# A change to a kernel

A Trainium2 kernel in Tile for eight cores. Each change is traced through the code before it is run; then its result is given, and at the end why.

## The inputs

From the reference program:

~~~python
kernel_name = 'mk_vit_tower_d1_tok_img1024_r4_a5fa00'
~~~

The reference program's inputs, by name, type and shape, before any split over the cores:

~~~text
x: bfloat16 [32, 3, 96, 96]
L0_tok_W: bfloat16 [256, 768]
L0_tok_b: bfloat16 [256]
L0_tok_pos_embd: bfloat16 [1, 36, 256]
L0_attn_wq: bfloat16 [1024, 256]
L0_attn_wk: bfloat16 [256, 256]
L0_attn_wv: bfloat16 [256, 256]
L0_attn_wo: bfloat16 [256, 1024]
L0_attn_q_norm_w: bfloat16 [64]
L0_attn_k_norm_w: bfloat16 [64]
L0_ffn_w_q: bfloat16 [256, 2048]
L0_ffn_bn_gamma: bfloat16 [2048]
L0_ffn_bn_beta: bfloat16 [2048]
L0_ffn_keys: bfloat16 [8, 64, 2, 128]
L0_ffn_down_embed: bfloat16 [4096, 256]
L0_ffn_up_embed: bfloat16 [4096, 256]
~~~

## The kernel

This version passes the check below.

~~~python
import concourse.bass as bass
import concourse.tile as tile
from concourse import mybir
F32 = mybir.dt.float32
BF = mybir.dt.bfloat16
U32 = mybir.dt.uint32
I32 = mybir.dt.int32
ALU = mybir.AluOpType
ACT = mybir.ActivationFunctionType
AX = mybir.AxisListType
def input_shard_spec():
    return {"x": (("core_a", "core_b", "hbm"), None, None, None)}
def kernel(tc, ins, outs):
    nc = tc.nc
    out = outs[0]
    ins = {k: v[tuple(slice(None) for _ in v.shape)] for k, v in ins.items()}
    out = out[:, :, :]
    with (
        tc.sbuf_pool(name="cst", bufs=1) as cst,
        tc.sbuf_pool(name="wrk", bufs=1) as wrk,
        tc.psum_pool(name="ps", bufs=5) as ps,
        tc.psum_pool(name="pt", bufs=2) as pt,
        tc.psum_pool(name="pw", bufs=1) as pw,
    ):
        def mm():
            return ps.tile([128, 512], F32, name="mm")
        def trp():
            return pt.tile([128, 8, 128], BF, name="tr")
        wz = cst.tile([128, 512], BF, name="wz")
        nc.vector.memset(wz[:], 0.0)
        wps = pw.tile([128, 512], F32, name="wps")
        def warm(n, cols=512):
            for _ in range(n):
                nc.tensor.matmul(wps[0:64, 0:cols], lhsT=wz[:, 0:64], rhs=wz[:, 0:cols], start=True, stop=True, skip_group_check=True)
        def fill(x, n, cols=512):
            with tc.issue_after(x.ins):
                warm(n, cols)
        warm(9)
        xs = cst.tile([128, 4, 6, 96], BF, name="xs")
        wt = cst.tile([128, 1792], BF, name="wt")
        nc.vector.memset(xs[32:64], 0.0)
        nc.vector.memset(wt[:, 1536:1792], 0.0)
        posb = cst.tile([72, 256], BF, name="posb")
        bb = cst.tile([72, 256], BF, name="bb")
        wqT = cst.tile([128, 2, 1024], BF, name="wqT")
        wkT = cst.tile([128, 2, 256], BF, name="wkT")
        wvT = cst.tile([128, 2, 256], BF, name="wvT")
        woT = cst.tile([128, 8, 256], BF, name="woT")
        kT = cst.tile([128, 2, 512], BF, name="kT")
        dT = cst.tile([128, 2, 4096], BF, name="dT")
        wfq = cst.tile([128, 2, 2048], BF, name="wfq")
        up = cst.tile([128, 32, 256], BF, name="up")
        gb = cst.tile([34, 128], BF, name="gb")
        ident = cst.tile([128, 128], BF, name="ident")
        nc.gpsimd.memset(ident[:], 1.0)
        nc.gpsimd.affine_select(out=ident[:], in_=ident[:], compare_op=ALU.is_equal, fill=0.0,
                                base=0, pattern=[[-1, 128]], channel_multiplier=1)
        nc.sync.dma_start(out=wt[:, 0:1536].rearrange("p (c k) -> p c k", c=2), in_=ins["L0_tok_W"].rearrange("(c p) k -> p c k", p=128))
        x = ins["x"]
        for b in range(4):
            for c in range(3):
                src = x[b, c].rearrange("(hp py) w -> py hp w", py=16)
                (nc.sync if b < 2 else nc.gpsimd).dma_start(out=xs[16 * c:16 * c + 16, b], in_=src)
        pe = ins["L0_tok_pos_embd"][0]
        nc.sync.dma_start(out=posb[0:36], in_=pe)
        nc.sync.dma_start(out=posb[36:72], in_=pe)
        nc.sync.dma_start(out=bb[:], in_=ins["L0_tok_b"].unsqueeze(0).to_broadcast([72, 256]))
        nc.sync.dma_start_transpose(out=wkT[:], in_=ins["L0_attn_wk"])
        nc.sync.dma_start_transpose(out=wqT[:], in_=ins["L0_attn_wq"])
        nc.sync.dma_start_transpose(out=wvT[:], in_=ins["L0_attn_wv"])
        nc.sync.dma_start_transpose(out=woT[:], in_=ins["L0_attn_wo"])
        nc.sync.dma_start_transpose(out=kT[:], in_=ins["L0_ffn_keys"].rearrange("h k p d -> (h k) (p d)"))
        nc.gpsimd.dma_start(out=gb[0:16], in_=ins["L0_ffn_bn_gamma"].rearrange("(c p) -> c p", p=128))
        nc.gpsimd.dma_start(out=gb[16:32], in_=ins["L0_ffn_bn_beta"].rearrange("(c p) -> c p", p=128))
        for i, nm in enumerate(("L0_attn_q_norm_w", "L0_attn_k_norm_w")):
            nc.gpsimd.dma_start(out=gb[32 + i:33 + i].rearrange("o (r d) -> o r d", r=2),
                                in_=ins[nm].unsqueeze(0).unsqueeze(1).to_broadcast([1, 2, 64]))
        bone1 = cst.tile([128, 128], BF, name="bone1")
        nc.gpsimd.memset(bone1[:], 0.0)
        nc.gpsimd.memset(bone1[0:64, 0:64], 1.0)
        nc.gpsimd.memset(bone1[64:128, 64:128], 1.0)
        epsq = cst.tile([128, 1], F32, name="epsq")
        nc.vector.memset(epsq[:], 0.01)
        epsl = cst.tile([128, 1], F32, name="epsl")
        nc.vector.memset(epsl[:], 1e-5)
        one = cst.tile([128, 1], F32, name="one")
        nc.vector.memset(one[:], 1.0)
        nc.scalar.preload_act_table_set("natural_log_exp_and_others")
        ev_i = [0]
        def evac(dst, src):
            ev_i[0] += 1
            if ev_i[0] % 2:
                nc.vector.tensor_copy(out=dst, in_=src)
            else:
                nc.scalar.copy(out=dst, in_=src)
        wT = cst.tile([128, 8, 256], BF, name="wT")
        for qt in range(2):
            t = trp()
            for j in range(4):
                for eh in range(2):
                    for ph in range(2):
                        o = 768 * eh + 8 * ph + 4 * qt + j
                        lm = nc.tensor.transpose(t[64 * ph:64 * ph + 64, 2 * j + eh, :], wt[:, o:o + 1009:16], ident[:])
            for k in range(2):
                evac(wT[:, 4 * qt + 2 * k:4 * qt + 2 * k + 2, :].rearrange("p a (b c) -> p (a b) c", b=2), t[:, 4 * k:4 * k + 4])
        fill(lm, 6)
        xf = xs[:].rearrange("p b h w -> p (b h w)")
        for tt in range(2):
            n = 1152 - (8 if tt else 0)
            nc.vector.tensor_copy(out=xf[64:128, 1152 * tt:1152 * tt + n], in_=xf[0:64, 1152 * tt + 8:1152 * tt + 8 + n])
        pb = wrk.tile([72, 256], F32, name="pb")
        nc.gpsimd.tensor_tensor(out=pb[:], in0=posb[:], in1=bb[:], op=ALU.add)
        h1 = wrk.tile([72, 2, 256], F32, name="h1")
        for tt in range(2):
            hp_ = mm()
            for px in range(8):
                lhs = xs[:].rearrange("p b hp (wp x) -> p (b hp) wp x", x=16)[:, 12 * tt:12 * tt + 12, :, px]
                lm = nc.tensor.matmul(hp_[0:72, 0:256], lhsT=lhs, rhs=wT[:, px, :], start=(px == 0), stop=(px == 7))
            nc.vector.tensor_tensor(out=h1[:, tt], in0=hp_[0:72, 0:256], in1=pb[:], op=ALU.add)
        fill(lm, 10)
        xnp = wrk.tile([128, 2, 4, 64], BF, name="xnp")
        nc.vector.memset(xnp[:], 0.0)
        qz = wrk.tile([128, 8, 4, 64], BF, name="qz")
        nc.vector.memset(qz[:], 0.0)
        kbd = wrk.tile([128, 2, 4, 2, 36], BF, name="kbd")
        nc.vector.memset(kbd[:], 0.0)
        vbd = wrk.tile([128, 4, 2, 2, 64], BF, name="vbd")
        nc.vector.memset(vbd[:], 0.0)
        pz = wrk.tile([128, 2, 16, 64], BF, name="pz")
        nc.vector.memset(pz[:], 0.0)
        rel = cst.tile([128, 36], F32, name="rel")
        for a in range(2):
            r = rel[64 * a:64 * a + 64]
            nc.gpsimd.iota(r, pattern=[[1, 36]], base=0, channel_multiplier=-1,
                           allow_small_or_imprecise_dtypes=True)
            nc.gpsimd.affine_select(out=r, in_=r, compare_op=ALU.is_ge, fill=-1e30,
                                    base=0, pattern=[[-1, 36]], channel_multiplier=1)
            nc.gpsimd.affine_select(out=r, in_=r, compare_op=ALU.is_ge, fill=-1e30,
                                    base=16, pattern=[[1, 36]], channel_multiplier=-1)
        bias = cst.tile([128, 16, 36], BF, name="bias")
        for h in range(16):
            nc.gpsimd.tensor_scalar(out=bias[:, h, :], in0=rel[:], scalar1=float(2.0 ** (-0.5 * (h + 1))),
                                    scalar2=None, op0=ALU.mult)
        iok = cst.tile([128, 64], U32, name="iok")
        nc.gpsimd.iota(iok[:].bitcast(I32), pattern=[[1, 64]], base=0, channel_multiplier=0)
        nc.gpsimd.dma_start(out=wfq[:], in_=ins["L0_ffn_w_q"].rearrange("(c p) k -> p c k", p=128))
        nc.sync.dma_start_transpose(out=dT[:], in_=ins["L0_ffn_down_embed"])
        nc.sync.dma_start(out=up[:], in_=ins["L0_ffn_up_embed"].rearrange("(u v) d -> u v d", v=32))
        hmask = cst.tile([128, 8], BF, name="hmask")
        nc.gpsimd.memset(hmask[:], 1.0)
        nc.gpsimd.affine_select(out=hmask[:], in_=hmask[:], compare_op=ALU.is_ge, fill=0.0,
                                base=0, pattern=[[-16, 8]], channel_multiplier=1)
        nc.gpsimd.affine_select(out=hmask[:], in_=hmask[:], compare_op=ALU.is_ge, fill=0.0,
                                base=15, pattern=[[16, 8]], channel_multiplier=-1)
        selr = cst.tile([128, 16], BF, name="selr")
        nc.vector.tensor_reduce(out=selr[:], in_=ident[:].rearrange("p (h t) -> p t h", t=16), axis=AX.X, op=ALU.max)
        def layernorm(src, dst, nm, tt):
            st = wrk.tile([72, 6], F32, name=nm + "st%d" % tt)
            mv = wrk.tile([72, 2], F32, name=nm + "mv%d" % tt)
            rs = wrk.tile([72, 1], F32, name=nm + "rs%d" % tt)
            nc.vector.bn_stats(out=st[:], in_=src[:, tt, :])
            nc.vector.bn_aggr(out=mv[:], in_=st[:])
            nc.scalar.activation(out=rs[:], in_=mv[:, 1:2], func=ACT.Ln, bias=epsl[0:72])
            nc.scalar.activation(out=rs[:], in_=rs[:], func=ACT.Exp, scale=-0.5)
            nc.vector.tensor_scalar(out=dst[:, tt, :], in0=src[:, tt, :], scalar1=mv[:, 0:1],
                                    scalar2=rs[:], op0=ALU.subtract, op1=ALU.mult)
        NS = 12
        io8 = cst.tile([128, 8, 72], BF, name="io8")
        nc.gpsimd.iota(io8[:], pattern=[[1, 8], [0, 72]], base=0, channel_multiplier=0, allow_small_or_imprecise_dtypes=True)
        io16 = cst.tile([128, 16, 72], BF, name="io16")
        nc.gpsimd.iota(io16[:], pattern=[[1, 16], [0, 72]], base=0, channel_multiplier=0, allow_small_or_imprecise_dtypes=True)
        iov = cst.tile([128, 64, NS], BF, name="iov")
        for a in range(2):
            li = nc.gpsimd.iota(iov[64 * a:64 * a + 64], pattern=[[1, 64], [0, NS]], base=-32 * a, channel_multiplier=0,
                           allow_small_or_imprecise_dtypes=True)
        sta = wrk.tile([128, 8, 32], F32, name="sta")
        with tc.issue_after(li.ins):
            nc.gpsimd.memset(sta[:], 0.0)
        xn = wrk.tile([72, 2, 256], BF, name="xn")
        for tt in range(2):
            layernorm(h1, xn, "l1", tt)
            t = trp()
            for kt in range(2):
                nc.tensor.transpose(t[:, kt, 0:72], xn[:, tt, 128 * kt:128 * kt + 128], ident[0:72, 0:72])
            nc.vector.tensor_copy(out=xnp[:, :, 2 * tt:2 * tt + 2, 0:36],
                                  in_=t[:, 0:2, 0:72].rearrange("p k (h q) -> p k h q", h=2))
        gbT = cst.tile([128, 34], F32, name="gbT")
        t = trp()
        nc.tensor.transpose(t[:, 0, 0:34], gb[:], ident[0:34, 0:34])
        nc.vector.tensor_copy(out=gbT[:], in_=t[:, 0, 0:34])
        ksc = cst.tile([128, 1], F32, name="ksc")
        nc.vector.scalar_tensor_tensor(out=ksc[:], in0=gbT[:, 32:33], scalar=0.125, in1=gbT[:, 33:34],
                                       op0=ALU.mult, op1=ALU.mult)
        xr = [xnp[:, kt, :, 0:36] for kt in range(2)]
        ssel = cst.tile([128, 200], BF, name="ssel")
        nc.vector.memset(ssel[:], 0.0)
        nc.vector.memset(ssel[0:64, 0:199:22], 1.0 / 64)
        nc.vector.memset(ssel[64:128, 1:200:22], 1.0 / 64)
        bsel = cst.tile([20, 20, 64], BF, name="bsel")
        nc.scalar.copy(out=bsel[:], in_=ident[0:20, 0:20].unsqueeze(2).to_broadcast([20, 20, 64]))
        bself = bsel[:].rearrange("m c d -> m (c d)")
        qs = wrk.tile([128, 10, 144], BF, name="qs")
        sqs = wrk.tile([128, 10, 144], BF, name="sqs")
        rsn = wrk.tile([20, 2, 144], F32, name="rsn")
        rsb_ = wrk.tile([20, 2, 144], BF, name="rsb")
        lm_ = [None]
        def proj(c0, n):
            qp = mm()
            for i in range(n):
                for kt in range(2):
                    lm = nc.tensor.matmul(qp[:, 144 * i:144 * i + 144], lhsT=(wqT if c0 < 8 else wkT)[:, kt, 128 * (c0 % 8 + i):128 * (c0 % 8 + i) + 128],
                                     rhs=xr[kt], start=(kt == 0), stop=(kt == 1))
            nc.scalar.copy(out=qs[:, c0:c0 + n].rearrange("p c t -> p (c t)"), in_=qp[:, 0:144 * n])
            nc.vector.tensor_tensor(out=sqs[:, c0:c0 + n], in0=qs[:, c0:c0 + n], in1=qs[:, c0:c0 + n], op=ALU.mult)
        def norms(half, cs):
            sp = mm()
            for i, c in enumerate(cs):
                lm_[0] = nc.tensor.matmul(sp[0:20, 0:144], lhsT=ssel[:, 20 * c:20 * c + 20], rhs=sqs[:, c], start=(i == 0), stop=(i == len(cs) - 1))
            fill(lm_[0], 4, 256)
            nc.scalar.activation(out=rsn[:, half], in_=sp[0:20, 0:144], func=ACT.Ln, bias=epsq[0:20])
            nc.scalar.activation(out=rsb_[:, half], in_=rsn[:, half], func=ACT.Exp, scale=-0.5)
        def bcast(half, c0, n):
            rp = mm()
            for i in range(n):
                nc.tensor.matmul(rp[:, 144 * i:144 * i + 144], lhsT=bself[:, 128 * (c0 + i):128 * (c0 + i) + 128], rhs=rsb_[:, half],
                                 start=True, stop=True, skip_group_check=True)
            return rp
        def qscale(half, c0, n):
            rp = bcast(half, c0, n)
            nc.vector.tensor_tensor(out=qz[:, c0:c0 + n, :, 0:36].rearrange("p c i q -> p (c i) q"),
                                    in0=qs[:, c0:c0 + n, :].rearrange("p c (i q) -> p (c i) q", q=36),
                                    in1=rp[:, 0:144 * n].rearrange("p (c q) -> p c q", q=36), op=ALU.mult)
        proj(8, 2)
        proj(0, 2)
        proj(2, 2)
        norms(0, [8, 9, 0, 1, 2, 3])
        proj(4, 2)
        proj(6, 2)
        rp = bcast(0, 8, 2)
        for par in range(2):
            sl = slice(64 * par, 64 * par + 64)
            nc.vector.scalar_tensor_tensor(
                out=kbd[sl, :, :, par, :].rearrange("p c i q -> p (c i) q"),
                in0=qs[sl, 8:10].rearrange("p c (i q) -> p (c i) q", q=36), scalar=ksc[sl, 0:1],
                in1=rp[sl, 0:288].rearrange("p (c q) -> p c q", q=36), op0=ALU.mult, op1=ALU.mult)
        qscale(0, 0, 2)
        qscale(0, 2, 2)
        norms(1, [4, 5, 6, 7])
        qscale(1, 4, 2)
        qscale(1, 6, 2)
        vp = mm()
        vpv = vp[:].rearrange("p (i j d) -> p i j d", i=4, j=2)
        for i in range(4):
            for par in range(2):
                for kt in range(2):
                    wv = wvT[:, kt, :].rearrange("p (j g d) -> p g j d", j=2, g=2)[:, par]
                    nc.tensor.matmul(vpv[64 * par:64 * par + 64, i], lhsT=xnp[:, kt, i, :], rhs=wv,
                                     start=(kt == 0), stop=(kt == 1))
        for par in range(2):
            sl = slice(64 * par, 64 * par + 64)
            evac(vbd[sl, :, :, par, :], vpv[sl])
        nmx = wrk.tile([128, 4, 8], F32, name="nmx")
        oT = wrk.tile([128, 8, 144], BF, name="oT")
        scp = {}
        def scores(g):
            b, hh = g // 2, g % 2
            sp = mm()
            nc.tensor.matmul(sp[:, 0:288], lhsT=ident[:], rhs=bias[:, 8 * hh:8 * hh + 8, :].rearrange("p h k -> p (h k)"),
                             start=True, stop=False, skip_group_check=True)
            for cc in range(4):
                c = 4 * hh + cc
                for a in range(2):
                    i = 2 * b + a
                    lm_[0] = nc.tensor.matmul(sp[64 * a:64 * a + 64, 72 * cc:72 * cc + 72], lhsT=qz[:, c, i, :],
                                     rhs=kbd[:, c % 2, i].rearrange("p h k -> p (h k)"),
                                     start=False, stop=True, skip_group_check=True)
            scp[g] = sp
            fill(lm_[0], 3, 128)
        def front(g):
            b, hh = g // 2, g % 2
            sv = scp[g][:, 0:288].rearrange("p (h k) -> p h k", k=36)
            nc.vector.tensor_reduce(out=nmx[:, g], in_=sv, axis=AX.X, op=ALU.max)
            sh = wrk.tile([128, 8, 36], F32, name="sh", bufs=2)
            nc.vector.tensor_tensor(out=sh[:], in0=sv, in1=nmx[:, g].unsqueeze(2).to_broadcast([128, 8, 36]), op=ALU.subtract)
            nc.scalar.activation(out=pz[:, b, 8 * hh:8 * hh + 8, 0:36], in_=sh[:], func=ACT.Exp)
        def back(g):
            b, hh = g // 2, g % 2
            t = trp()
            for cc in range(4):
                c = 4 * hh + cc
                nc.tensor.transpose(t[:, cc, :], pz[:, b, 2 * c:2 * c + 2, :].rearrange("p h k -> p (h k)"), ident[:])
            tv = t[:, 0:4].rearrange("p c (a q) -> p c a q", a=2)[:, :, :, 0:36]
            ptt = wrk.tile([128, 4, 2, 36], BF, name="ptt", bufs=2)
            nc.vector.tensor_copy(out=ptt[:], in_=tv)
            op = mm()
            o_ = op[:, 0:288].rearrange("p (cc j a q) -> p j cc a q", cc=2, j=2, a=2)
            dn_ = mm()
            nc.tensor.matmul(dn_[:, 0:288], lhsT=bone1[:], rhs=ptt[:].rearrange("p c a q -> p (c a q)"), start=True, stop=True)
            for j in range(2):
                for a in range(2):
                    lm_[0] = nc.tensor.matmul(o_[:, j, :, a, :], lhsT=vbd[:, 2 * b + a, j].rearrange("p h d -> p (h d)"),
                                     rhs=ptt[:].rearrange("p (cc j) a q -> p j cc a q", j=2)[:, j, :, a, :],
                                     start=True, stop=True, skip_group_check=True)
            fill(lm_[0], 3, 128)
            rc = wrk.tile([128, 288], F32, name="rc", bufs=2)
            nc.scalar.activation(out=rc[:], in_=dn_[:, 0:288], func=ACT.Ln)
            nc.scalar.activation(out=rc[:], in_=rc[:], func=ACT.Exp, scale=-1.0)
            nc.vector.tensor_tensor(out=oT[:, 4 * hh:4 * hh + 4, 72 * b:72 * b + 72],
                                    in0=op[:, 0:288].rearrange("p (c t) -> p c t", c=4),
                                    in1=rc[:].rearrange("p (c t) -> p c t", c=4), op=ALU.mult)
        h2 = wrk.tile([72, 2, 256], F32, name="h2")
        x2 = wrk.tile([72, 2, 256], BF, name="x2")
        x2T = wrk.tile([128, 2, 144], BF, name="x2T")
        qb = wrk.tile([128, 16, 144], BF, name="qb")
        bs = wrk.tile([128, 16, 2, 6], F32, name="bs")
        qr = wrk.tile([128, 2, 8, 128], BF, name="qr")
        with tc.issue_after(li.ins):
            nc.gpsimd.memset(qr[:], 0.0)
        def attn_out(tt):
            ap_ = mm()
            for c in range(8):
                lm = nc.tensor.matmul(ap_[0:72, 0:256], lhsT=oT[:, c, 72 * tt:72 * tt + 72], rhs=woT[:, c, :],
                                      start=(c == 0), stop=(c == 7))
            fill(lm, 9 if tt else 2, 256)
            nc.vector.tensor_tensor(out=h2[:, tt], in0=ap_[0:72, 0:256], in1=h1[:, tt], op=ALU.add)
            layernorm(h2, x2, "l2", tt)
        def x2_turn(tt):
            t = trp()
            for kt in range(2):
                nc.tensor.transpose(t[:, kt, 0:72], x2[:, tt, 128 * kt:128 * kt + 128], ident[0:72, 0:72])
            nc.vector.tensor_copy(out=x2T[:, :, 72 * tt:72 * tt + 72].rearrange("p k (r h) -> p k h r", h=2),
                                  in_=t[:, 0:2, 0:72].rearrange("p k (h r) -> p k h r", h=2))
        def ffn_q(tt):
            for c0, n in ((0, 6), (6, 5), (11, 5)):
                qp = mm()
                for i in range(n):
                    for kt in range(2):
                        lm = nc.tensor.matmul(qp[:, 72 * i:72 * i + 72], lhsT=wfq[:, kt, 128 * (c0 + i):128 * (c0 + i) + 128],
                                              rhs=x2T[:, kt, 72 * tt:72 * tt + 72], start=(kt == 0), stop=(kt == 1))
                for i in range(n):
                    nc.vector.bn_stats(out=bs[:, c0 + i, tt, :], in_=qp[:, 72 * i:72 * i + 72])
                nc.scalar.copy(out=qb[:, c0:c0 + n, 72 * tt:72 * tt + 72], in_=qp[:, 0:72 * n].rearrange("p (c t) -> p c t", t=72))
            if tt:
                fill(lm, 24, 256)
        scores(0)
        front(0)
        scores(1)
        front(1)
        scores(2)
        back(0)
        front(2)
        scores(3)
        back(1)
        front(3)
        back(2)
        attn_out(0)
        back(3)
        x2_turn(0)
        attn_out(1)
        ffn_q(0)
        x2_turn(1)
        ffn_q(1)
        h2b = wrk.tile([72, 2, 2, 256], BF, name="h2b")
        with tc.issue_after(li.ins):
            nc.gpsimd.tensor_copy(out=h2b[:, :, 0], in_=h2[:])
            nc.gpsimd.tensor_tensor(out=h2b[:, :, 1], in0=h2[:], in1=h2b[:, :, 0], op=ALU.subtract)
        st = wrk.tile([128, 2, 16], F32, name="st")
        ms = wrk.tile([128, 16, 4], F32, name="ms")
        m2 = wrk.tile([128, 16, 4], F32, name="m2")
        bsv = bs[:].rearrange("p c t (e k) -> p c (t e) k", e=2)
        nc.vector.tensor_scalar(out=ms[:], in0=bsv[:, :, :, 1], scalar1=0.125, scalar2=None, op0=ALU.mult)
        nc.vector.scalar_tensor_tensor(out=m2[:], in0=ms[:], scalar=2.0, in1=ms[:], op0=ALU.mult, op1=ALU.mult)
        nc.vector.scalar_tensor_tensor(out=m2[:], in0=bsv[:, :, :, 2], scalar=1.0 / 1152, in1=m2[:], op0=ALU.mult, op1=ALU.add)
        nc.vector.tensor_reduce(out=st[:, 0, :], in_=ms[:], axis=AX.X, op=ALU.add)
        nc.vector.tensor_reduce(out=st[:, 1, :], in_=m2[:], axis=AX.X, op=ALU.add)
        with tc.collective(replica_groups=[list(range(8))], shared_outs=[sta[:]], sems=1) as cc:
            (recv,) = cc.sems
            inc = cc.remote_dma_broadcast_einops(sta[:], st[:].rearrange("p a b -> p (a b)"), remote_sem=recv, repeat="R p f -> S p R f")
            cc.wait_inc(recv, inc, acquire=[sta[:]])
        S = wrk.tile([128, 32], F32, name="S")
        nc.vector.tensor_reduce(out=S[:], in_=sta[:].rearrange("p r c -> p c r"), axis=AX.X, op=ALU.add)
        var = wrk.tile([128, 16], F32, name="var")
        nc.vector.scalar_tensor_tensor(out=var[:], in0=S[:, 0:16], scalar=1.0 / 16, in1=S[:, 0:16], op0=ALU.mult, op1=ALU.mult)
        nc.vector.tensor_tensor(out=var[:], in0=S[:, 16:32], in1=var[:], op=ALU.subtract)
        nc.scalar.activation(out=var[:], in_=var[:], func=ACT.Ln, bias=epsl[:])
        nc.scalar.activation(out=var[:], in_=var[:], func=ACT.Exp, scale=-0.5)
        bna = wrk.tile([128, 16], F32, name="bna")
        bnc = wrk.tile([128, 16], F32, name="bnc")
        nc.vector.tensor_tensor(out=bna[:], in0=var[:], in1=gbT[:, 0:16], op=ALU.mult)
        nc.vector.scalar_tensor_tensor(out=bnc[:], in0=S[:, 0:16], scalar=-0.25, in1=bna[:], op0=ALU.mult, op1=ALU.mult)
        nc.vector.tensor_tensor(out=bnc[:], in0=gbT[:, 16:32], in1=bnc[:], op=ALU.add)
        qn = wrk.tile([128, 16, 144], BF, name="qn")
        for c in range(16):
            if c % 8 in (2, 6) or c == 12:
                nc.gpsimd.tensor_scalar(out=qn[:, c, :], in0=qb[:, c, :], scalar1=bna[:, c:c + 1], scalar2=bnc[:, c:c + 1],
                                        op0=ALU.mult, op1=ALU.add)
            elif c % 8 in (1, 5) or c == 11:
                ql = nc.scalar.activation(out=qn[:, c, :], in_=qb[:, c, :], func=ACT.Identity, scale=bna[:, c:c + 1], bias=bnc[:, c:c + 1])
            else:
                nc.vector.tensor_scalar(out=qn[:, c, :], in0=qb[:, c, :], scalar1=bna[:, c:c + 1], scalar2=bnc[:, c:c + 1],
                                        op0=ALU.mult, op1=ALU.add)
        for p in range(2):
            diag = qr[:, p].rearrange("q h t -> q (h t)")
            dap = bass.AP(diag.tensor, diag.offset, [diag.ap[0], [144, 8], [1, 16]])
            nc.vector.tensor_copy(out=dap, in_=qn[:, 8 * p:8 * p + 8, 128:144])
        sk = wrk.tile([128, 18, 64], U32, name="sk")
        mx = wrk.tile([128, 18, 8], F32, name="mx")
        M6 = 0xFFFFFFC0
        for p in range(2):
            sp = mm()
            for h in range(8):
                nc.tensor.matmul(sp[:, 64 * h:64 * h + 64], lhsT=qn[:, 8 * p + h, 0:128], rhs=kT[:, p, 64 * h:64 * h + 64], start=True, stop=True,
                                 skip_group_check=True)
            nc.vector.scalar_tensor_tensor(out=sk[:, 9 * p:9 * p + 8, :], in0=sp[:].bitcast(U32).rearrange("p (h k) -> p h k", k=64),
                                           scalar=M6, in1=iok[:].unsqueeze(1).to_broadcast([128, 8, 64]),
                                           op0=ALU.bitwise_and, op1=ALU.bitwise_or)
            for g in range(8):
                nc.vector.max(out=mx[:, 9 * p + g, :], in_=sk[:, 9 * p + g, :].bitcast(F32))
        sp = mm()
        for p in range(2):
            for h in range(8):
                nc.tensor.matmul(sp[:, 64 * p:64 * p + 64], lhsT=qr[:, p, h, :], rhs=kT[:, p, 64 * h:64 * h + 64], start=(h == 0), stop=(h == 7),
                                 skip_group_check=True)
        nc.vector.scalar_tensor_tensor(out=sk[:, 8:18:9, :], in0=sp[:, 0:128].bitcast(U32).rearrange("p (a k) -> p a k", k=64),
                                       scalar=M6, in1=iok[:].unsqueeze(1).to_broadcast([128, 2, 64]),
                                       op0=ALU.bitwise_and, op1=ALU.bitwise_or)
        for p in range(2):
            nc.vector.max(out=mx[:, 9 * p + 8, :], in_=sk[:, 9 * p + 8, :].bitcast(F32))
        H = wrk.tile([128, 144, 32], BF, name="H")
        hm = [None]
        def hgroup(v0, after):
            n = min(3, 32 - v0)
            hp_ = mm() if v0 % 9 == 6 else trp()[:].rearrange("p a b -> p (a b)").bitcast(F32)
            for i in range(n):
                for kt in range(2):
                    hm[0] = lm = nc.tensor.matmul(hp_[:, 144 * i:144 * i + 144], lhsT=dT[:, kt, :].rearrange("p (u v) -> p v u", v=32)[:, v0 + i, :], rhs=x2T[:, kt, :],
                                     start=(kt == 0), stop=(kt == 1))
            if v0 == 30:
                fill(lm, 5, 256)
            with tc.issue_after(after.ins):
                gl = nc.scalar.activation(out=H[:].rearrange("p t v -> p v t")[:, v0:v0 + n, :],
                                          in_=hp_[:, 0:144 * n].rearrange("p (v t) -> p v t", t=144), func=ACT.Gelu_apprx_tanh)
            return gl
        for v0 in range(0, 27, 3):
            gl = hgroup(v0, ql)
            if v0 == 3:
                fill(hm[0], 16, 256)
        with tc.issue_after(gl.ins):
            nc.scalar.preload_act_table_set("natural_log_exp_and_others")
        idx = wrk.tile([128, 18, 8], U32, name="idx")
        nc.vector.tensor_scalar(out=idx[:, 0:9], in0=mx[:, 0:9].bitcast(U32), scalar1=63, scalar2=6,
                                op0=ALU.bitwise_and, op1=ALU.logical_shift_left)
        nc.vector.tensor_scalar(out=idx[:, 9:18], in0=mx[:, 9:18].bitcast(U32), scalar1=63, scalar2=None, op0=ALU.bitwise_and)
        dl = wrk.tile([128, 18, 8], F32, name="dl")
        nc.vector.scalar_tensor_tensor(out=dl[:], in0=mx[:], scalar=0.5, in1=mx[:, :, 0:1].to_broadcast([128, 18, 8]),
                                       op0=ALU.subtract, op1=ALU.subtract)
        V = wrk.tile([128, 9, 20], F32, name="V")
        E = wrk.tile([128, 9, 20], U32, name="E")
        def pairs(eng, eng0, o, a, op, op0):
            ax, ay = a[:, 0:9], a[:, 9:18]
            eng0.tensor_tensor(out=o[:, :, 0:8], in0=ax[:, :, 0:1].to_broadcast([128, 9, 8]), in1=ay, op=op0)
            eng.tensor_tensor(out=o[:, :, 8:12], in0=ax[:, :, 1:2].to_broadcast([128, 9, 4]), in1=ay[:, :, 0:4], op=op)
            eng.tensor_tensor(out=o[:, :, 12:16].rearrange("p g (a b) -> p g a b", b=2),
                              in0=ax[:, :, 2:4].unsqueeze(3).to_broadcast([128, 9, 2, 2]),
                              in1=ay[:, :, 0:2].unsqueeze(2).to_broadcast([128, 9, 2, 2]), op=op)
            eng.tensor_tensor(out=o[:, :, 16:20], in0=ax[:, :, 4:8], in1=ay[:, :, 0:1].to_broadcast([128, 9, 4]), op=op)
        pairs(nc.vector, nc.vector, V, dl, ALU.add, ALU.add)
        pairs(nc.gpsimd, nc.vector, E, idx, ALU.add, ALU.bitwise_or)
        nc.vector.scalar_tensor_tensor(out=E[:], in0=V[:].bitcast(U32), scalar=0xFFFFF000, in1=E[:],
                                       op0=ALU.bitwise_and, op1=ALU.bitwise_or)
        top = wrk.tile([128, 9, 8], F32, name="top")
        for g in range(9):
            nc.vector.max(out=top[:, g, :], in_=E[:, g, :].bitcast(F32))
        ui = wrk.tile([128, 3, 72], U32, name="ui")
        topf = top[:].rearrange("p g k -> p (g k)")
        nc.vector.tensor_scalar(out=ui[:, 0], in0=topf.bitcast(U32), scalar1=20, scalar2=29,
                                op0=ALU.logical_shift_left, op1=ALU.logical_shift_right)
        nc.vector.tensor_scalar(out=ui[:, 1], in0=topf.bitcast(U32), scalar1=23, scalar2=28,
                                op0=ALU.logical_shift_left, op1=ALU.logical_shift_right)
        nc.vector.tensor_scalar(out=ui[:, 2], in0=topf.bitcast(U32), scalar1=31, scalar2=None, op0=ALU.bitwise_and)
        arr = wrk.tile([128, 4, 72], BF, name="arr")
        nc.gpsimd.tensor_copy(out=arr[:, 0:3], in_=ui[:])
        ex = wrk.tile([128, 9, 8], F32, name="ex")
        es = wrk.tile([128, 9], F32, name="es")
        rex = wrk.tile([128, 4, 8, 8], BF, name="rex")
        sc = wrk.tile([128, 4, 72], BF, name="sc")
        idv = ident[:].rearrange("p (s h) -> p h s", h=2)
        srv = selr[:].rearrange("p (s h) -> p h s", h=2)
        def spread(j0, j1, f):
            n = j1 - j0
            nc.vector.tensor_tensor(out=rex[:, j0:j1], in0=arr[:, j0:j1, 64:72].unsqueeze(2).to_broadcast([128, n, 8, 8]),
                                    in1=hmask[:].unsqueeze(1).unsqueeze(3).to_broadcast([128, n, 8, 8]), op=ALU.mult)
            tp = mm()
            tpv = tp[:, 0:72 * n].rearrange("p (j s) -> p j s", j=n)
            for j in range(n):
                for hf in range(2):
                    o_ = tpv[64 * hf:64 * hf + 64, j]
                    nc.tensor.matmul(o_[:, 0:64], lhsT=arr[:, j0 + j, 0:64], rhs=idv[:, hf], start=True, stop=True, skip_group_check=True)
                    lm = nc.tensor.matmul(o_[:, 64:72], lhsT=rex[:, j0 + j].rearrange("p a b -> p (a b)"), rhs=srv[:, hf],
                                          start=True, stop=True, skip_group_check=True)
            fill(lm, f, 256)
            nc.vector.tensor_copy(out=sc[:, j0:j1], in_=tpv)
        el = nc.scalar.activation(out=ex[:], in_=top[:], func=ACT.Exp, bias=one[:])
        hgroup(27, el)
        hgroup(30, el)
        spread(0, 3, 4)
        nc.vector.tensor_reduce(out=es[:], in_=ex[:], axis=AX.X, op=ALU.add)
        nc.vector.reciprocal(out=es[:], in_=es[:])
        nc.vector.tensor_tensor(out=arr[:, 3].rearrange("p (g k) -> p g k", k=8), in0=ex[:],
                                in1=es[:].unsqueeze(2).to_broadcast([128, 9, 8]), op=ALU.mult)
        spread(3, 4, 12)
        O1 = wrk.tile([128, 8, 72], BF, name="O1")
        O2 = wrk.tile([128, 16, 72], BF, name="O2")
        nc.vector.tensor_tensor(out=O1[:], in0=io8[:], in1=sc[:, 0].unsqueeze(1).to_broadcast([128, 8, 72]), op=ALU.is_equal)
        nc.vector.tensor_tensor(out=O2[:], in0=io16[:], in1=sc[:, 1].unsqueeze(1).to_broadcast([128, 16, 72]), op=ALU.is_equal)
        nc.vector.tensor_tensor(out=O1[:], in0=O1[:], in1=sc[:, 3].unsqueeze(1).to_broadcast([128, 8, 72]), op=ALU.mult)
        WH = wrk.tile([128, 2, 2, 36, 32], BF, name="WH")
        ob = wrk.tile([72, 2, 256], BF, name="ob")
        Hv = H[:].rearrange("p (s h) v -> p s h v", h=2)
        every = wrk.tile([72, 2, 8, 256], BF, name="every")
        of = out.rearrange("b n e -> (b n) e").rearrange("(r t p) e -> t p r e", r=8, t=2)
        obT = wrk.tile([128, 2, 2, 72], BF, name="obT")
        def final(tt, r0, r1, dhs=(0, 1)):
            n = r1 - r0
            for dh in dhs:
                op = mm()
                o_ = op[:, 0:2 * n]
                dsl = slice(128 * dh, 128 * dh + 128)
                rid = ident[0:72, 0:72].rearrange("p (h r) -> p h r", h=2)[:, :, r0:r1]
                for i in range(2):
                    nc.tensor.matmul(o_, lhsT=h2b[:, tt, i, dsl], rhs=rid, start=(i == 0), stop=False)
                for v in range(32):
                    lm = nc.tensor.matmul(o_, lhsT=up[:, v, dsl], rhs=WH[:, tt, :, r0:r1, v], start=False, stop=(v == 31))
                nc.vector.tensor_copy(out=obT[:, tt, dh].rearrange("p (h r) -> p h r", h=2)[:, :, r0:r1],
                                      in_=o_.rearrange("p (h r) -> p h r", h=2))
        def turn(tt):
            for dh in range(2):
                t = trp()
                nc.tensor.transpose(t[0:72, 0, :], obT[:, tt, dh], ident[:])
                nc.vector.tensor_copy(out=ob[:, tt, 128 * dh:128 * dh + 128], in_=t[0:72, 0, :])
        def gather(tt):
            with tc.collective(replica_groups=[list(range(8))], shared_outs=[every[:, tt]], sems=1) as cc:
                (recv,) = cc.sems
                inc = cc.remote_dma_broadcast_einops(every[:, tt], ob[:, tt], remote_sem=recv, repeat="R p f -> S p R f")
                cc.wait_inc(recv, inc, acquire=[every[:, tt]])
            nc.sync.dma_start(out=of[tt], in_=every[:, tt])
        for g in range(6):
            tt = g // 3
            s0 = NS * g
            Bc = wrk.tile([128, 64, NS], BF, name="Bc", bufs=2)
            nc.vector.tensor_tensor(out=Bc[:], in0=iov[:], in1=sc[:, 2, s0:s0 + NS].unsqueeze(1).to_broadcast([128, 64, NS]),
                                    op=ALU.is_equal)
            A = wrk.tile([128, 8, 16, NS], BF, name="A", bufs=3)
            eng = nc.gpsimd if g in (1, 4) else nc.vector
            eng.tensor_tensor(out=A[:], in0=O1[:, :, s0:s0 + NS].unsqueeze(2).to_broadcast([128, 8, 16, NS]),
                              in1=O2[:, :, s0:s0 + NS].unsqueeze(1).to_broadcast([128, 8, 16, NS]), op=ALU.mult)
            Av = A[:].rearrange("p a b s -> p (a b) s")
            for k in range(2):
                wp = mm()
                for j in range(6):
                    lm = nc.tensor.matmul(wp[:, 64 * j:64 * j + 64], lhsT=Av[:, :, 6 * k + j], rhs=Bc[:, :, 6 * k + j],
                                     start=True, stop=True, skip_group_check=True)
                wpv = wp[:, 0:384].rearrange("p (s h v) -> p s h v", h=2, v=32)
                r0 = s0 + 6 * k - 36 * tt
                who = WH[:, tt, :, r0:r0 + 6, :].rearrange("p h s v -> p s h v")
                we = wrk.tile([128, 6, 2, 32], BF, name="we", bufs=3)
                nc.scalar.copy(out=we[:], in_=wpv)
                nc.vector.tensor_tensor(out=who, in0=we[:], in1=Hv[:, s0 + 6 * k:s0 + 6 * k + 6], op=ALU.mult)
            if g in (0, 1, 2):
                fill(lm, 6, 256)
            if g == 3:
                final(0, 0, 36, (0,))
            if g == 4:
                final(0, 0, 36, (1,))
                turn(0)
                gather(0)
        final(1, 0, 24)
        final(1, 24, 36)
        turn(1)
        gather(1)
~~~

## The check

Each version is built for the chip and then run in the instruction-level simulator with its race detector on. The run must end, and the outputs must be finite and agree with the reference within bounds. A version can fail by a data race, a semaphore race, a deadlock, NaN or inf, wrong values, a read of memory that it has not written, or a refusal by the build. The simulator fills memory that was never written with NaN and refuses most reads of bytes that still belong to an earlier tile. Tile gives a tile its slot at its first write; tiles of one tag take their slots in the order in which the code first writes them, while other ready work may be reordered; a deadlock over slots is found when the kernel is built. The race detector takes semaphore waits and drains, with what follows from them, as order. Queue order serves between TensorE's matmuls and transposes, except in the row-tile case below; on another engine it does not order a compute instruction's write after an earlier compute instruction's read, whatever the distance. It also counts as data races, when nothing orders them, two engines on one PSUM bank and 32-partition quadrant, reads included; two matmuls from different row tiles of one tiling mode into one bank and quadrant; and two Pool instructions in which different Q7 cores both read or both write the same 16 partitions, the cores being counted from each operand's start partition. A wait on an engine's compute instruction covers its earlier compute instructions. Most reads of SBUF or PSUM bytes last written under another tensor's name are refused, padding included.

## Change 1, to the kernel above

~~~diff
--- before.py
+++ after.py
@@ -169,6 +169,8 @@
         nc.gpsimd.iota(io8[:], pattern=[[1, 8], [0, 72]], base=0, channel_multiplier=0, allow_small_or_imprecise_dtypes=True)
         io16 = cst.tile([128, 16, 72], BF, name="io16")
         nc.gpsimd.iota(io16[:], pattern=[[1, 16], [0, 72]], base=0, channel_multiplier=0, allow_small_or_imprecise_dtypes=True)
+        ioh = cst.tile([128, 32, NS], BF, name="ioh")
+        nc.gpsimd.iota(ioh[:], pattern=[[1, 32], [0, NS]], base=0, channel_multiplier=0, allow_small_or_imprecise_dtypes=True)
         iov = cst.tile([128, 64, NS], BF, name="iov")
         for a in range(2):
             li = nc.gpsimd.iota(iov[64 * a:64 * a + 64], pattern=[[1, 64], [0, NS]], base=-32 * a, channel_multiplier=0,
@@ -275,7 +277,7 @@
                                      rhs=kbd[:, c % 2, i].rearrange("p h k -> p (h k)"),
                                      start=False, stop=True, skip_group_check=True)
             scp[g] = sp
-            fill(lm_[0], 3, 128)
+            fill(lm_[0], 5, 128)
         def front(g):
             b, hh = g // 2, g % 2
             sv = scp[g][:, 0:288].rearrange("p (h k) -> p h k", k=36)
@@ -301,7 +303,7 @@
                     lm_[0] = nc.tensor.matmul(o_[:, j, :, a, :], lhsT=vbd[:, 2 * b + a, j].rearrange("p h d -> p (h d)"),
                                      rhs=ptt[:].rearrange("p (cc j) a q -> p j cc a q", j=2)[:, j, :, a, :],
                                      start=True, stop=True, skip_group_check=True)
-            fill(lm_[0], 3, 128)
+            fill(lm_[0], 5, 128)
             rc = wrk.tile([128, 288], F32, name="rc", bufs=2)
             nc.scalar.activation(out=rc[:], in_=dn_[:, 0:288], func=ACT.Ln)
             nc.scalar.activation(out=rc[:], in_=rc[:], func=ACT.Exp, scale=-1.0)
@@ -321,17 +323,17 @@
             for c in range(8):
                 lm = nc.tensor.matmul(ap_[0:72, 0:256], lhsT=oT[:, c, 72 * tt:72 * tt + 72], rhs=woT[:, c, :],
                                       start=(c == 0), stop=(c == 7))
-            fill(lm, 9 if tt else 2, 256)
+            fill(lm, 5, 128)
             nc.vector.tensor_tensor(out=h2[:, tt], in0=ap_[0:72, 0:256], in1=h1[:, tt], op=ALU.add)
             layernorm(h2, x2, "l2", tt)
         def x2_turn(tt):
             t = trp()
             for kt in range(2):
                 nc.tensor.transpose(t[:, kt, 0:72], x2[:, tt, 128 * kt:128 * kt + 128], ident[0:72, 0:72])
-            nc.vector.tensor_copy(out=x2T[:, :, 72 * tt:72 * tt + 72].rearrange("p k (r h) -> p k h r", h=2),
-                                  in_=t[:, 0:2, 0:72].rearrange("p k (h r) -> p k h r", h=2))
-        def ffn_q(tt):
-            for c0, n in ((0, 6), (6, 5), (11, 5)):
+            return nc.vector.tensor_copy(out=x2T[:, :, 72 * tt:72 * tt + 72].rearrange("p k (r h) -> p k h r", h=2),
+                                         in_=t[:, 0:2, 0:72].rearrange("p k (h r) -> p k h r", h=2))
+        def ffn_q(tt, gs):
+            for c0, n in gs:
                 qp = mm()
                 for i in range(n):
                     for kt in range(2):
@@ -340,8 +342,8 @@
                 for i in range(n):
                     nc.vector.bn_stats(out=bs[:, c0 + i, tt, :], in_=qp[:, 72 * i:72 * i + 72])
                 nc.scalar.copy(out=qb[:, c0:c0 + n, 72 * tt:72 * tt + 72], in_=qp[:, 0:72 * n].rearrange("p (c t) -> p c t", t=72))
-            if tt:
-                fill(lm, 24, 256)
+                if c0 == 11:
+                    fill(lm, 24 if tt else 4, 256)
         scores(0)
         front(0)
         scores(1)
@@ -357,9 +359,12 @@
         back(3)
         x2_turn(0)
         attn_out(1)
-        ffn_q(0)
-        x2_turn(1)
-        ffn_q(1)
+        gs = ((0, 6), (6, 5), (11, 5))
+        ffn_q(0, gs[:1])
+        xc = x2_turn(1)
+        with tc.issue_after(xc.ins):
+            ffn_q(0, gs[1:])
+        ffn_q(1, gs)
         h2b = wrk.tile([72, 2, 2, 256], BF, name="h2b")
         with tc.issue_after(li.ins):
             nc.gpsimd.tensor_copy(out=h2b[:, :, 0], in_=h2[:])
@@ -547,27 +552,35 @@
         for g in range(6):
             tt = g // 3
             s0 = NS * g
-            Bc = wrk.tile([128, 64, NS], BF, name="Bc", bufs=2)
-            nc.vector.tensor_tensor(out=Bc[:], in0=iov[:], in1=sc[:, 2, s0:s0 + NS].unsqueeze(1).to_broadcast([128, 64, NS]),
-                                    op=ALU.is_equal)
-            A = wrk.tile([128, 8, 16, NS], BF, name="A", bufs=3)
+            sv_ = sc[:, 2, s0:s0 + NS].unsqueeze(1)
+            if g < 3:
+                Bc = wrk.tile([128, 32, NS], BF, name="Bh", bufs=3)
+                nc.vector.tensor_tensor(out=Bc[:], in0=ioh[:], in1=sv_.to_broadcast([128, 32, NS]), op=ALU.is_equal)
+            else:
+                Bc = wrk.tile([128, 64, NS], BF, name="Bc", bufs=3)
+                nc.vector.tensor_tensor(out=Bc[:], in0=iov[:], in1=sv_.to_broadcast([128, 64, NS]), op=ALU.is_equal)
+            A = wrk.tile([128, 8, 16, NS], BF, name="A", bufs=6)
             eng = nc.gpsimd if g in (1, 4) else nc.vector
             eng.tensor_tensor(out=A[:], in0=O1[:, :, s0:s0 + NS].unsqueeze(2).to_broadcast([128, 8, 16, NS]),
                               in1=O2[:, :, s0:s0 + NS].unsqueeze(1).to_broadcast([128, 8, 16, NS]), op=ALU.mult)
             Av = A[:].rearrange("p a b s -> p (a b) s")
+            we = wrk.tile([128, 12, 2, 32], BF, name="we", bufs=2)
             for k in range(2):
                 wp = mm()
                 for j in range(6):
-                    lm = nc.tensor.matmul(wp[:, 64 * j:64 * j + 64], lhsT=Av[:, :, 6 * k + j], rhs=Bc[:, :, 6 * k + j],
-                                     start=True, stop=True, skip_group_check=True)
-                wpv = wp[:, 0:384].rearrange("p (s h v) -> p s h v", h=2, v=32)
-                r0 = s0 + 6 * k - 36 * tt
-                who = WH[:, tt, :, r0:r0 + 6, :].rearrange("p h s v -> p s h v")
-                we = wrk.tile([128, 6, 2, 32], BF, name="we", bufs=3)
-                nc.scalar.copy(out=we[:], in_=wpv)
-                nc.vector.tensor_tensor(out=who, in0=we[:], in1=Hv[:, s0 + 6 * k:s0 + 6 * k + 6], op=ALU.mult)
-            if g in (0, 1, 2):
-                fill(lm, 6, 256)
+                    s_ = 6 * k + j
+                    if g < 3:
+                        for hf in range(2):
+                            sl = slice(64 * hf, 64 * hf + 64)
+                            nc.tensor.matmul(wp[:, 64 * j + 32 * hf:64 * j + 32 * hf + 32], lhsT=Av[sl, :, s_], rhs=Bc[sl, :, s_],
+                                             start=True, stop=True, skip_group_check=True)
+                    else:
+                        nc.tensor.matmul(wp[:, 64 * j:64 * j + 64], lhsT=Av[:, :, s_], rhs=Bc[:, :, s_],
+                                         start=True, stop=True, skip_group_check=True)
+                nc.scalar.copy(out=we[:, 6 * k:6 * k + 6], in_=wp[:, 0:384].rearrange("p (s h v) -> p s h v", h=2, v=32))
+            r0 = s0 - 36 * tt
+            nc.vector.tensor_tensor(out=WH[:, tt, :, r0:r0 + 12, :].rearrange("p h s v -> p s h v"), in0=we[:],
+                                    in1=Hv[:, s0:s0 + 12], op=ALU.mult)
             if g == 3:
                 final(0, 0, 36, (0,))
             if g == 4:
~~~

### Trace

1. The diff, hunk by hunk.
 - New constant `ioh` [128, 32, 12] BF in `cst`, written by one Pool iota.
 - `scores` and `back`: fill 3 becomes 5, writing `wps`.
 - `attn_out`: the fill becomes `fill(lm, 5, 128)`. `x2_turn` returns its copy. `ffn_q` takes a list of groups, with its fill under `if c0 == 11`.
 - Call order: `ffn_q(0, gs[:1])`, `x2_turn(1)`, then `ffn_q(0, gs[1:])` under `issue_after(xc.ins)`, then `ffn_q(1, gs)`.
 - Last loop: new tag `Bh` (3 slots); `Bc` goes from 2 to 3, `A` from 3 to 6; `we` becomes [128, 12, 2, 32] with 2 slots. For g < 3 each token pair's matmul becomes two of 64 rows. One product into `WH` replaces two, and the fills after g = 0, 1, 2 go.

2. `ioh`: the pattern `[[1, 32], [0, NS]]` with channel multiplier 0 gives 0..31 on every partition. The only writer is that iota and the readers are the `is_equal` lines for g = 0, 1, 2, under the same name. The integers 0..31 are exact in BF. This closes.

3. Fills: they write `wps[0:64, ...]` from `wz`, all on TensorE, with 128 rows and 64 output columns. `wps` lives in the pool `pw`, whose slot no other tile uses. Nothing reads `wps`, so more or fewer of them change only timing. `lm` in `ffn_q` is bound in the inner loop before `if c0 == 11`. For `gs[:1]`, c0 = 0 and no fill is traced. This closes.

4. Could the new order of `ffn_q` form a cycle? `xc` needs the transposes of `x2[:, 1]`, which need `layernorm` on `h2[:, 1]`, which needs `attn_out(1)`, traced earlier. None of these needs groups (6, 5) or (11, 5) of tt = 0. `issue_after` puts only that block's instructions on `xc`'s engine, the `bn_stats`, behind `xc`. In tag `mm`, with 5 slots, the `attn_out(1)` tile and the first `ffn_q` tile are written before, and their readers wait for nothing later. `bs` is still written for c = 0..15 on both tt: 0–5, 6–10, 11–15. The order closes without a cycle.

5. Does SBUF hold the growth? `ioh` adds 768 bytes. `A` is 8·16·12·2 = 3072 bytes, three more slots: 9216. `Bh` is 768·3 = 2304, and `Bc` adds one slot of 1536. `we` goes from 3·768 = 2304 to 2·1536 = 3072, adding 768. Growth is 14592 bytes. Adding up the printed tiles gives about 79008 for `cst` and 125376 for `wrk`, together about 204400 bytes. The Trainium skill (SBUF page) puts usable space at about 208 KiB, 212992 bytes on trn2. Some 8 KiB remain, so the build has room.

6. Values of the split for g < 3. In the old form `iov` held 0..63 on partitions 0–63 and -32..31 on 64–127. The lower half therefore matched columns 0..31 and the upper half columns 32..63. One 128-row matmul put the two tokens side by side in 64 columns. The new form contracts rows 0:64 into columns 64j..64j+31 and rows 64:128 into 64j+32..64j+63. First trip j = 0: 0:32 and 32:64. Middle j = 3: 192:224 and 224:256. Last j = 5: 320:352 and 352:384. The arithmetic is the same.

7. The evacuation: `we[:, 6 * k:6 * k + 6]` takes 384 values for k = 0 and for k = 1, filling all 12 token pairs before the product reads them. `r0 = s0 - 36 * tt` is 0, 12, 24 for g = 0..2 and again for g = 3..5, so `r0:r0 + 12` ends at 36. `Hv[:, s0:s0 + 12]` ends at 72. `final(0, ...)` after g = 3 reads `WH[:, 0]`, complete after g = 2. Shapes and coverage close.

8. Tags: each of `A`, `Bh`, `Bc`, `we` is written in loop order; their readers are the matmuls or the product of the same trip. `A` with 6 slots never reuses one. `Bh` with 3 slots serves exactly three trips. `we` with 2 slots waits at g = 2 for the product of g = 0, already traced. No cycle over slots appears.

9. Which array tiles do the split matmuls use? At g = 0, k = 0, j = 0:
 - hf = 0: `lhsT=Av[0:64, :, 0]`, `rhs=Bc[0:64, :, 0]`, output `wp[:, 0:32]`.
 - hf = 1: `lhsT=Av[64:128, :, 0]`, `rhs=Bc[64:128, :, 0]`, output `wp[:, 32:64]`.
 The operands are BF, start at partitions 0 and 64, and have 64 rows and 128 output partitions. The Trainium skill (TensorE page) derives the row tile from where the operands start in SBUF, so these are row tiles 0 and 64 of one 64-row mode.

10. Does anything order the pair? Both write `wp`, [128, 512] F32, exactly 2048 bytes, one bank, and both cover all four quadrants. Nothing between them waits; they stand next to each other on TensorE. Disjoint columns give no shelter: the Trainium skill (PSUM page) says that two TensorE writes from different row tiles of one tiling mode into one bank and quadrant collide, and that software has to synchronise them. It measures an error from 4 fp32 columns per matmul, and here there are 32. Two TensorE instructions in one tensor get only queue order from Tile, which does not serve across row tiles.

11. Do other trips differ? At j = 1 the hf = 0 matmul again follows an hf = 1 matmul into the same bank. Each of g = 0, 1, 2 with k = 0, 1 has 12 such writes, alternating 0, 64, 0, 64. For g >= 3 the 128-row form is kept and no row tiles differ. The conflict thus recurs on every schedule for the first three trips.

12. Weighing: the fills, the `ffn_q` order, the space, the indices and the slots close. The split by row halves does not: adjacent unsynchronised matmuls from row tiles 0 and 64 write one PSUM bank in all quadrants. Nothing at the build is seen to refuse it, and the sums would otherwise be right. The forecast is a data race reported on `wp` at g = 0.

Verdict before the run: it fails with a data race (chance of passing: 4 in 100).

### Result

The version failed with a data race.

~~~text
concourse.bass_interp.WorkerRaceCondition: Worker process crashed during simulation: 1 (exit code 1), 2 (exit code 1), 3 (exit code 1), 4 (exit code 1), 5 (exit code 1), 6 (exit code 1), 7 (exit code 1), 8 (exit code 1)
Worker 1 raised bass_rust.PsumBankConflict: PSUM bank conflict (core 0): PE WRITE(mm_1132) and the earlier PE WRITE(mm_1132) both use PSUM bank 1, partitions 0-31, and nothing orders them: the earlier instruction is PE instruction #1052 and engine PE is only synchronized with PE instructions through #1026. PSUM collision: two Tensor Engine matmuls from different row tiles (stationary operands at SBUF partitions 0 and 64, tiling mode 64x128) write the same PSUM bank quadrant (partitions 0-127 and 0-127) without ordering. The PE array runs different row tiles of one tiling mode concurrently; on  [cut]
Prior Instruction I-1133 :  PE Matmult out=[dt.float32@mm_1132_set:[[512, 128], [1, 32]]] in=[dt.bfloat16@Bh_1127_set:[[384, 64], [12, 32]], dt.bfloat16@A_1129_set:[[1536, 64], [12, 128]]] start_tensor_calc=True stop_tensor_calc=True tile_size=(64, 128) tile_position=(0, 0) ldweights=False  layer=timed_kernel
Current Instruction I-1134 :  PE Matmult out=[dt.float32@mm_1132_set+32:[[512, 128], [1, 32]]] in=[dt.bfloat16@Bh_1127_set+24576:[[384, 64], [12, 32]], dt.bfloat16@A_1129_set+98304:[[1536, 64], [12, 128]]] start_tensor_calc=True stop_tensor_calc=True tile_size=(64, 128) tile_position=(64, 0) ldweights=False  layer=timed_kernel
Prior Instruction Traceback:
File "kernel.py", line 575, in kernel
nc.tensor.matmul(wp[:, 64 * j + 32 * hf:64 * j + 32 * hf + 32], lhsT=Av[sl, :, s_], rhs=Bc[sl, :, s_],
~~~

## Why change 1 failed

Another version passed the same check. Against the failing version (the hunks that bear on the fault; one other is left out):

~~~diff
--- before.py
+++ after.py
@@ -552,35 +548,25 @@
         for g in range(6):
             tt = g // 3
             s0 = NS * g
-            sv_ = sc[:, 2, s0:s0 + NS].unsqueeze(1)
-            if g < 3:
-                Bc = wrk.tile([128, 32, NS], BF, name="Bh", bufs=3)
-                nc.vector.tensor_tensor(out=Bc[:], in0=ioh[:], in1=sv_.to_broadcast([128, 32, NS]), op=ALU.is_equal)
-            else:
-                Bc = wrk.tile([128, 64, NS], BF, name="Bc", bufs=3)
-                nc.vector.tensor_tensor(out=Bc[:], in0=iov[:], in1=sv_.to_broadcast([128, 64, NS]), op=ALU.is_equal)
+            Bc = wrk.tile([128, 32, NS], BF, name="Bc", bufs=6)
+            nc.vector.tensor_tensor(out=Bc[:], in0=ioh[:], in1=sc[:, 2, s0:s0 + NS].unsqueeze(1).to_broadcast([128, 32, NS]), op=ALU.is_equal)
             A = wrk.tile([128, 8, 16, NS], BF, name="A", bufs=6)
             eng = nc.gpsimd if g in (1, 4) else nc.vector
             eng.tensor_tensor(out=A[:], in0=O1[:, :, s0:s0 + NS].unsqueeze(2).to_broadcast([128, 8, 16, NS]),
                               in1=O2[:, :, s0:s0 + NS].unsqueeze(1).to_broadcast([128, 8, 16, NS]), op=ALU.mult)
             Av = A[:].rearrange("p a b s -> p (a b) s")
-            we = wrk.tile([128, 12, 2, 32], BF, name="we", bufs=2)
-            for k in range(2):
-                wp = mm()
-                for j in range(6):
-                    s_ = 6 * k + j
-                    if g < 3:
-                        for hf in range(2):
-                            sl = slice(64 * hf, 64 * hf + 64)
-                            nc.tensor.matmul(wp[:, 64 * j + 32 * hf:64 * j + 32 * hf + 32], lhsT=Av[sl, :, s_], rhs=Bc[sl, :, s_],
-                                             start=True, stop=True, skip_group_check=True)
-                    else:
-                        nc.tensor.matmul(wp[:, 64 * j:64 * j + 64], lhsT=Av[:, :, s_], rhs=Bc[:, :, s_],
-                                         start=True, stop=True, skip_group_check=True)
-                nc.scalar.copy(out=we[:, 6 * k:6 * k + 6], in_=wp[:, 0:384].rearrange("p (s h v) -> p s h v", h=2, v=32))
+            we = wrk.tile([128, 2, 12, 32], BF, name="we", bufs=2)
+            wps_ = [mm(), mm()]
+            for j in range(12):
+                for hf in range(2):
+                    sl = slice(64 * hf, 64 * hf + 64)
+                    nc.tensor.matmul(wps_[hf][:, 32 * j:32 * j + 32], lhsT=Av[sl, :, j], rhs=Bc[sl, :, j],
+                                     start=True, stop=True, skip_group_check=True)
+            for hf in range(2):
+                nc.scalar.copy(out=we[:, hf].rearrange("p s v -> p (s v)"), in_=wps_[hf][:, 0:384])
             r0 = s0 - 36 * tt
-            nc.vector.tensor_tensor(out=WH[:, tt, :, r0:r0 + 12, :].rearrange("p h s v -> p s h v"), in0=we[:],
-                                    in1=Hv[:, s0:s0 + 12], op=ALU.mult)
+            nc.vector.tensor_tensor(out=WH[:, tt, :, r0:r0 + 12, :], in0=we[:],
+                                    in1=Hv[:, s0:s0 + 12].rearrange("p s h v -> p h s v"), op=ALU.mult)
             if g == 3:
                 final(0, 0, 36, (0,))
             if g == 4:
~~~

For g < 3 each token pair issues two matmuls back to back: `lhsT=Av[sl, :, s_]` with `sl` 0:64, then 64:128, both into the same `wp`, at columns `64 * j + 32 * hf`. The message shows the pair, I-1133 and I-1134: tile_size (64, 128), tile positions (0, 0) and (64, 0), outputs at `mm_1132_set` and 32 elements on, one PSUM bank, partitions 0-127 both. PE is synchronized only through #1026, while the earlier one is #1052, so nothing orders them.

The deciding rule stands in the message and in the Trainium skill (PSUM page): different row tiles of one tiling mode may not write one bank and quadrant together, and software must order them. Disjoint columns do not help.

In the repair `wps_ = [mm(), mm()]` with `wps_[hf][:, 32 * j:32 * j + 32]` gives each row half its own 2 KiB bank. Within a trip, matmuls from different row tiles then write different banks, and those sharing a bank share a row tile; a later trip that takes over a slot of `mm` waits for the readers of its earlier tile. That is a cure, not a silenced check; the new layout of `we` and the product into `WH` follow from it.

By the skill's measurement such a pair raises a collision on a chip: error 1004 at four or more fp32 columns per matmul, and here there are 32. The failing kernel itself was not run on a chip.

The trace in hindsight. Steps 9 and 10 decided it: the row tiles 0 and 64, the single bank, and queue order that does not serve across row tiles; the message confirms tile size, positions and bank sharing.

Recounted: `A` 3072 bytes a slot, growth 768 + 9216 + 2304 + 1536 + 768 = 14592, the 12 writes per `wp`, and the column ranges of step 6 all hold. The failing version reached the simulator, so the build accepted the space and the slots, which settles steps 5 and 8 and the cycle doubt of step 4. The values of step 6 for the split were not run to the end in this version.

To carry over. When a matmul is split by contraction rows into operands starting at different SBUF partitions, check that each row tile's output goes to its own PSUM tile, because disjoint columns of one bank and TensorE queue order do not keep row tiles apart.
